# A change to a kernel

A Trainium2 kernel in raw Bass. Each change is traced through the code before it is run; then its result is given, and at the end why.

## The inputs

The reference program's inputs, by name, type and shape:

~~~text
dense_ctx: float32 [512, 16]
ids: int32 [512, 32]
tbl_0: float32 [1000, 128]
tbl_1: float32 [1250, 128]
tbl_2: float32 [1250, 128]
tbl_3: float32 [125000, 128]
tbl_4: float32 [12500, 128]
tbl_5: float32 [1000, 128]
tbl_6: float32 [12500, 128]
tbl_7: float32 [12500, 128]
tbl_8: float32 [12500, 128]
tbl_9: float32 [12500, 128]
tbl_10: float32 [1250, 128]
tbl_11: float32 [1000, 128]
tbl_12: float32 [1000, 128]
tbl_13: float32 [1000, 128]
tbl_14: float32 [1250, 128]
tbl_15: float32 [12500, 128]
tbl_16: float32 [1250, 128]
tbl_17: float32 [1250, 128]
tbl_18: float32 [1250, 128]
tbl_19: float32 [12500, 128]
tbl_20: float32 [12500, 128]
tbl_21: float32 [1000, 128]
tbl_22: float32 [1000, 128]
tbl_23: float32 [1000, 128]
tbl_24: float32 [1250, 128]
tbl_25: float32 [1250, 128]
tbl_26: float32 [1000, 128]
tbl_27: float32 [1000, 128]
tbl_28: float32 [1000, 128]
tbl_29: float32 [1250, 128]
tbl_30: float32 [1250, 128]
tbl_31: float32 [1250, 128]
W_top1: float32 [512, 512]
b_top1: float32 [512]
W_top2: float32 [512, 256]
b_top2: float32 [256]
W_top3: float32 [256, 1]
~~~

## The kernel

This version passes the check below. Parts that the changes do not touch are left out, as marked.

~~~python
import concourse.bass as bass
from concourse import mybir
from contextlib import ExitStack
P = 128
B, F, D = 512, 32, 128
ROWS = [1000, 1250, 1250, 125000, 12500, 1000, 12500, 12500, 12500, 12500, 1250, 1000, 1000, 1000,
        1250, 12500, 1250, 1250, 1250, 12500, 12500, 1000, 1000, 1000, 1250, 1250, 1000, 1000,
        1000, 1250, 1250, 1250]
PICK = 15
PICKED = sorted(range(F), key=lambda f: (ROWS[f], f))[:PICK]
GATHERED = [f for f in range(F) if f not in PICKED]
SLOTS = GATHERED + PICKED
GF = len(GATHERED)
KR = [-(-ROWS[f] // P) for f in PICKED]
# ... lines 15 to 36 stand in the diff
MORE = GF - 4 * TB
BANKS = 1 + BLK // SUB
NB = BLOCKS * BANKS
# ... lines 40 to 51 stand in the diff
H1, H2 = 512, 256
N1, N2 = H1 // P, H2 // P
PARTS = [(0, 2), (2, 3), (3, 4)]
def build(nc, row_ids, pick_ids, tables, lone, picked, context, w1, w2, small, y):
    f32, f32r, i32, i16 = mybir.dt.float32, mybir.dt.float32r, mybir.dt.int32, mybir.dt.int16
    ALU = mybir.AluOpType
    ACT = mybir.ActivationFunctionType
    ctx = ExitStack()
    with ctx:
        def sb(name, shape, dt):
            return ctx.enter_context(nc.sbuf_tensor(name, shape, dt))
        def pb(name):
            return ctx.enter_context(nc.psum_tensor(name, [P, B], f32))
        def sem(name):
            return ctx.enter_context(nc.semaphore(name))
        ident = sb("ident", [P, P], f32)
        id_sb = sb("id_sb", [P, 2, TILE0[NB]], i32)
        row_no = sb("row_no", [P, TILE0[NB]], i32)
        rows = sb("rows", [P, ROWS_HELD, TB, D], f32)
# ... lines 71 to 100 stand in the diff
                 [pick_ps[1][:, BLK * n:BLK * (n + 1)] for n in range(N2)],
                 [bank[:, 0:BLK] for bank in (dot_ps[1][1], dot_ps[0][0])]]
        y_ps = [pick_ps[0][0:1, 0:2 * BLK], pick_ps[0][0:1, 2 * BLK:3 * BLK], pick_ps[1][0:1, 0:BLK]]
        last_dot_ps = [dot_ps[1][1], dot_ps[0][1]]
# ... lines 105 to 111 stand in the diff
        weights_in = sem("weights_in")
        rows_in = [sem(f"rows_in{i}") for i in range(ROWS_HELD)]
        late_rows_in = sem("late_rows_in")
        stored = sem("stored")
        ident_ready = sem("ident_ready")
        own_rows_made = sem("own_rows_made")
        own_row_ready = sem("own_row_ready")
        row_no_ready = sem("row_no_ready")
        high_ready = sem("high_ready")
        low_ready = sem("low_ready")
        onehot_dve = sem("onehot_dve")
# ... lines 123 to 129 stand in the diff
        dots = sem("dots")
        dots_act = sem("dots_act")
        dots_dve = sem("dots_dve")
        dots_stored = [sem(f"dots_stored{r}") for r in range(BLOCKS)]
        pairs_in = [sem(f"pairs_in{r}") for r in range(BLOCKS)]
        h1_done = sem("h1_done")
        h1_act = sem("h1_act")
        h1_dve = sem("h1_dve")
        h2_done = sem("h2_done")
        h2_act = sem("h2_act")
        h2_dve = sem("h2_dve")
        y_done = sem("y_done")
# ... lines 142 to 149 stand in the diff
        def copy_dots(copy, grp, j):
            at = GRP // 4 * (grp % 2) + GRP // 8 * j
            return copy(dot_sb[:, grp // 2 % 2, :, at:at + GRP // 8],
                        dot_ps[grp % 2][j][:, :].rearrange("p (g c) -> p c g", c=2 * F))
        def dots_store(queue, r, s):
            queue.dma_start(dot_out[r][s, 0:F * F, :].rearrange("(a j) g -> a j g", j=F),
                            dot_sb[32 * s:32 * s + 32, r % 2, F * (s % 2):F * (s % 2) + F, :]
                            ).then_inc(dots_stored[r], 16)
        def pairs_load(queue, r, q):
            skewed = dot_out[r].rearrange("s (a x) g -> a s x g", x=F + 1)
            queue.dma_start(pairs[32 * q:32 * q + 32, r, :, :, :].rearrange("a s c g -> a s (c g)"),
                            skewed[:, :, 1 + PC * q:1 + PC * (q + 1), :].rearrange("a s c g -> a s (c g)")
                            ).then_inc(pairs_in[r], 16)
        def y_out(copy, r0, r1, sums):
            return copy(y_row[:, BLK * r0:BLK * r1].rearrange("p (r g s) -> p r s g", r=r1 - r0, s=4),
                        sums.rearrange("p (r s g) -> p r s g", r=r1 - r0, s=4))
        def copy_last_emb(copy, half):
            b0 = B - SUB + SUB // 2 * half
            return copy(emb[:, b0:b0 + SUB // 2, 0:4 * TB],
                        turn_ps[(NB - 1 + half) % 2][:, 0:2 * P].rearrange("p (b f) -> p b f", f=4 * TB))
        def copy_last_dots(copy, half):
            at = BLK // 4 - GRP // 8 + GRP // 16 * half
            return copy(dot_sb[:, LAST % 2, :, at:at + GRP // 16],
                        last_dot_ps[half][:, 0:B // 2].rearrange("p (g c) -> p c g", c=2 * F))
# ... lines 174 to 204 stand in the diff
                sp.wait_ge(dots_act, 2 * r + 2 + (r == LAST))
                sp.wait_ge(dots_dve, 2 * r + 2)
                for s in mine(r):
                    dots_store(sp, r, s)
            def block_in(r):
                sp.wait_ge(dots_stored[r], 64)
                for q in mine(r):
                    pairs_load(sp, r, q)
            def mine(r):
                return range(4 if r == 2 else 2)
            block_out(0)
            block_in(0)
            block_out(1)
            block_in(1)
            block_out(2)
            block_in(2)
            block_out(LAST)
            block_in(LAST)
            sp.wait_ge(y_copied, 3)
            sp.dma_start(y.rearrange("b o -> o b"), y_row[:, :]).then_inc(stored, 16)
            sp.wait_ge(stored, 16)
        @block.gpsimd
        def _(pool):
            for i, k in enumerate(STEPS):
                pool.iota(own_row_i[:, i, 0:k], [[1, k]], base=0, channel_multiplier=k).then_inc(own_rows_made, 1)
            pool.memset(ident[:, :], 0.0).then_inc(ident_ready, 1)
            pool.wait_ge(ident_ready, 1)
            pool.affine_select(out=ident[:, :], in_=ident[:, :], compare_op=ALU.not_equal, fill=1.0,
                               base=0, pattern=[[-1, P]], channel_multiplier=1).then_inc(ident_ready, 1)
            pool.wait_ge(row_ids_in, 16)
            for k in range(NB):
                if k == 1:
                    pool.wait_ge(row_no_ready, 1)
                if k >= ROWS_HELD:
                    pool.wait_ge(turned, k - ROWS_HELD + 1)
                for i in range(TILES[k]):
                    c = TILE0[k] + i
                    if pace(c) > 0:
                        pool.wait_ge(picked_done, pace(c))
                    one_table = k % BANKS == 0
                    pool.indirect_dma_start(
                        rows[:, k % ROWS_HELD, i, :], None, lone if one_table else tables,
                        bass.IndirectOffsetOnAxis(ap=id_sb[:, 0, c:c + 1] if one_table else row_no[:, c:c + 1], axis=0)
# ... lines 248 to 272 stand in the diff
            def dots_out(grp):
                dve.wait_ge(dots, 2 * grp + 2)
                if grp >= 4:
                    dve.wait_ge(dots_stored[grp // 2 - 2], 64)
                copy_dots(dve.tensor_copy, grp, 1).then_inc(dots_dve, 1)
            dve.wait_ge(own_rows_made, len(STEPS))
            for i, k in enumerate(STEPS):
                dve.tensor_copy(own_row[:, i, 0:k], own_row_i[:, i, 0:k]).then_inc(own_row_ready, 1)
            dve.wait_ge(row_ids_in, 16)
            dve.tensor_tensor(row_no[:, :], id_sb[:, 0, :], id_sb[:, 1, :].bitcast(f32), ALU.add).then_inc(row_no_ready, 1)
# ... lines 283 to 320 stand in the diff
                    last = relu(h1[:, n, BLK * r:BLK * (r + 1)], h1_ps[r][n], b1, n)
                last.then_inc(h1_dve, 1)
            for grp in range(GROUPS - 2):
                dots_out(grp)
            relu1(0)
            relu1(1)
            dots_out(GROUPS - 2)
            dve.wait_ge(turned, NB + 1)
            copy_last_emb(dve.tensor_copy, 1).then_inc(last_emb_dve, 1)
            dve.wait_ge(dots, 2 * GROUPS)
            copy_last_dots(dve.tensor_copy, 0).then_inc(dots_dve, 1)
            relu1(2)
            for part in (0, 1):
                dve.wait_ge(h2_done, part + 1)
                for n in range(N2):
                    last = relu(h2[:, n, samples(part)], h2_ps[part][n], b2, n)
                last.then_inc(h2_dve, 1)
            for n in (1, 3):
                dve.wait_ge(h1_done, BLOCKS + n)
                relu(h1[:, n, samples(2)], h1_ps[LAST][n], b1, n).then_inc(h1_dve, 1)
            dve.wait_ge(h2_done, 4)
            relu(h2[:, 1, samples(2)], h2_ps[2][1], b2, 1).then_inc(h2_dve, 1)
            dve.wait_ge(y_done, 2)
            y_out(dve.tensor_copy, 2, 3, y_ps[1]).then_inc(y_copied, 1)
        @block.scalar
        def _(act):
            def copy(out, in_):
# ... lines 348 to 377 stand in the diff
                if u == 0:
                    out = emb[:, BLK * r:BLK * (r + 1), 4 * TB:GF]
                    in_ = turn_ps[k % 2][:, 0:MORE * P].rearrange("p (f b) -> p b f", f=MORE)
                else:
                    b0 = BLK * r + SUB * (u - 1)
                    out = emb[:, b0:b0 + SUB, 0:4 * TB].rearrange("p b (i f) -> p i b f", i=TB)
                    in_ = turn_ps[k % 2][:, :].rearrange("p (i b f) -> p i b f", i=TB, f=4)
                copy(out, in_).then_inc(emb_ready, 1)
            def dots_out(grp):
                act.wait_ge(dots, 2 * grp + 1)
# ... lines 388 to 416 stand in the diff
                for s in (2, 3):
                    dots_store(act, r, s)
            def half_in(r):
                act.wait_ge(dots_stored[r], 64)
                for q in (2, 3):
                    pairs_load(act, r, q)
            emb_out(TURNED - 1)
            dots_out(0)
            dots_out(1)
            half_out(0)
            emb_out(TURNED)
            dots_out(2)
            dots_out(3)
            half_in(0)
            for k in range(TURNED + 1, NB - 5):
                emb_out(k)
            half_out(1)
            dots_out(4)
            dots_out(5)
            emb_out(NB - 5)
            emb_out(NB - 4)
            half_in(1)
            dots_out(6)
            emb_out(NB - 3)
            emb_out(NB - 2)
            dots_out(7)
            act.wait_ge(turned, NB)
            copy_last_emb(copy, 0).then_inc(emb_ready, 1)
            act.wait_ge(dots, 2 * GROUPS + 1)
            copy_last_dots(copy, 1).then_inc(dots_act, 1)
            act.wait_ge(dots_dve, GROUPS)
            act.wait_ge(dots_act, GROUPS + 1)
            for s in (2, 3):
                dots_store(act, LAST, s)
            act.wait_ge(dots_stored[LAST], 64)
            for q in (2, 3):
                pairs_load(act, LAST, q)
            for n in (0, 2):
                act.wait_ge(h1_done, BLOCKS + n)
                relu(h1[:, n, samples(2)], h1_ps[LAST][n], b1, n).then_inc(h1_act, 1)
            act.wait_ge(y_done, 1)
            y_out(copy, 0, 2, y_ps[0]).then_inc(y_copied, 1)
            act.wait_ge(h2_done, 3)
            relu(h2[:, 0, samples(2)], h2_ps[2][0], b2, 0).then_inc(h2_act, 1)
            act.wait_ge(y_done, 3)
# ... lines 462 to 484 stand in the diff
                    pe.wait_ge(emb_ready, k - 1)
                for i in range(TILES[k]):
                    last = pe.transpose(turn_ps[k % 2][:, i * P:(i + 1) * P], rows[:, k % ROWS_HELD, i, :], ident[:, :])
                last.then_inc(turned, 1)
            def last_turn(half):
                k = NB - 1
                if half:
                    pe.wait_ge(late_rows_in, 16 * TB // 2)
                else:
                    pe.wait_ge(rows_in[k % ROWS_HELD], 16 * (sum(TILES[k % ROWS_HELD:k + 1:ROWS_HELD]) - TB // 2))
                pe.wait_ge(emb_ready, k - 1 + half)
                for i in range(2):
                    last = pe.transpose(turn_ps[(k + half) % 2][:, i * P:(i + 1) * P],
                                        rows[:, k % ROWS_HELD, 2 * half + i, :], ident[:, :])
                last.then_inc(turned, 1)
            def dot(grp, j):
                r, half = divmod(2 * grp + j, BANKS - 1)
                pe.wait_ge(emb_ready, BANKS * r + half + 2)
                if grp >= 2:
                    if j == 0:
                        pe.wait_ge(dots_act, grp - 1)
                    else:
                        pe.wait_ge(dots_dve, grp - 1)
                dot_pairs(dot_ps[grp % 2][j], GRP * grp + GRP // 2 * j, GRP // 4)
            def dot_pairs(bank, b0, n):
                for i in range(n):
                    g, h = divmod(i, 2)
                    e = emb[:, b0 + 2 * i:b0 + 2 * i + 2, :].rearrange("p b f -> p (b f)")
                    out = bank[64 * h:64 * h + 64, 64 * g:64 * g + 64]
                    last = pe.matmul(out, e, e, start=True, stop=True, tile_position=(0, 64 * h))
                last.then_inc(dots, 1)
            def last_dot(half):
                if half:
                    pe.wait_ge(last_emb_dve, 1)
                    pe.wait_ge(dots_dve, GROUPS - 1)
                else:
                    pe.wait_ge(emb_ready, NB)
                    pe.wait_ge(dots_dve, GROUPS - 2)
                dot_pairs(last_dot_ps[half], B - SUB + SUB // 2 * half, GRP // 8)
            def dot_group(grp):
                dot(grp, 0)
                dot(grp, 1)
            def sum1(r, n):
                for c in range(PC):
                    last = pe.matmul(h1_ps[r][n], w1_sb[:, c, n * P:(n + 1) * P], pairs[:, r:r + 1, :, c, :],
                                     start=(c == 0), stop=(c == PC - 1))
                return last
            def layer1(r):
                pe.wait_ge(pairs_in[r], 64)
                for n in range(N1):
                    last = sum1(r, n)
                last.then_inc(h1_done, 1)
            def sum2(part, n, c):
                return pe.matmul(h2_ps[part][n], w2_sb[:, c, n * P:(n + 1) * P], h1[:, c, samples(part)],
                                 start=(c == 0), stop=(c == N1 - 1))
            def sum3(part):
                for c in range(N2):
                    last = pe.matmul(y_ps[part], w3[:, c:c + 1], h2[:, c, samples(part)],
                                     start=(c == 0), stop=(c == N2 - 1))
                return last
            pe.wait_ge(ident_ready, 2)
# ... lines 546 to 560 stand in the diff
                turn(k)
            dot_group(4)
            dot_group(5)
            turn(NB - 5)
            turn(NB - 4)
            dot(6, 0)
            pe.wait_ge(weights_in, 64)
            layer1(0)
            layer1(1)
            turn(NB - 3)
            turn(NB - 2)
            dot(6, 1)
            dot(7, 0)
            last_turn(0)
            pe.wait_ge(pairs_in[2], 64)
            pe.wait_ge(h1_dve, 1)
            sum1(2, 0)
            last_dot(0)
            last_turn(1)
            sum1(2, 1)
            last_dot(1)
            sum1(2, 2)
            sum1(2, 3).then_inc(h1_done, 1)
            pe.wait_ge(h1_dve, 2)
            pe.wait_ge(dots_act, GROUPS - 1)
            for n in range(N2):
                for c in range(N1):
                    last = sum2(0, n, c)
            last.then_inc(h2_done, 1)
            pe.wait_ge(h1_dve, 3)
            for n in range(N2):
                for c in range(N1):
                    last = sum2(1, n, c)
            last.then_inc(h2_done, 1)
            pe.wait_ge(pairs_in[LAST], 64)
            pe.wait_ge(emb_ready, NB)
            pe.wait_ge(dots_dve, GROUPS)
            pe.wait_ge(dots_act, GROUPS + 1)
            for n in range(N1):
                sum1(LAST, n).then_inc(h1_done, 1)
            pe.wait_ge(h2_dve, 2)
            sum3(0).then_inc(y_done, 1)
            for c in range(N1):
                if c % 2:
                    pe.wait_ge(h1_dve, BLOCKS + c // 2)
                else:
                    pe.wait_ge(h1_act, 1 + c // 2)
                for n in range(N2):
                    last = sum2(2, n, c)
                    if c == N1 - 1:
                        last.then_inc(h2_done, 1)
            pe.wait_ge(y_copied, 1)
            sum3(1).then_inc(y_done, 1)
            pe.wait_ge(h2_act, 1)
            pe.wait_ge(h2_dve, 3)
            sum3(2).then_inc(y_done, 1)
def layout(inputs):
    import numpy as np
    ids = np.asarray(inputs["ids"])
    tbl = [np.asarray(inputs[f"tbl_{f}"]) for f in range(F)]
    start = np.cumsum([0] + [ROWS[f] for f in GATHERED])[:GF].astype(np.float32)
    def by_gather(a):
        tiles = []
        for r in range(BLOCKS):
            of = a[BLK * r:BLK * (r + 1)]
            tiles += [of[:, f] for f in range(4 * TB, GF)]
            tiles += [of[SUB * u:SUB * (u + 1), 4 * i:4 * i + 4].reshape(P) for u in range(BLK // SUB) for i in range(TB)]
        tiles[-TB:] = [of[BLK - SUB + 8 * i:BLK - SUB + 8 * i + 8, 0:4 * TB].reshape(P) for i in range(TB)]
        return np.stack(tiles, axis=1)
    starts = by_gather(np.broadcast_to(start, (B, GF)))
    row_ids = np.stack([by_gather(ids[:, GATHERED]), starts.view(ids.dtype)], axis=1)
    order = np.arange(B).reshape(BLOCKS, BLK // 4, 4).transpose(0, 2, 1).reshape(B)
    context = np.asarray(inputs["dense_ctx"])[order].T.reshape(CTX, BLOCKS, 4, BLK // 4).transpose(1, 2, 0, 3)
    w_top1 = np.asarray(inputs["W_top1"])
    place = np.zeros((F, F), np.int64)
    iu, ju = np.triu_indices(F, k=1)
    place[iu, ju] = place[ju, iu] = np.arange(len(iu))
    w1 = np.zeros((F, PAIR_K, H1), w_top1.dtype)
    for a in range(F - 1):
        for k in range(PAIR_K):
            i, j = divmod((F + 1) * a + k + 1, F)
            w1[a, k] = w_top1[place[SLOTS[i], SLOTS[j]]]
    w1[F - 1] = w_top1[len(iu):]
    small = np.concatenate([np.asarray(inputs["b_top1"]).reshape(N1, P).T,
                            np.asarray(inputs["b_top2"]).reshape(N2, P).T,
                            np.asarray(inputs["W_top3"]).reshape(N2, P).T], axis=1)
    return {
        "row_ids": np.ascontiguousarray(row_ids),
        "pick_ids": np.ascontiguousarray(np.broadcast_to(
            np.ascontiguousarray(ids[:, PICKED].T).view(np.int16)[:, ::2], (P, PICK, B))),
        "tables": np.concatenate([tbl[f] for f in GATHERED[:4 * TB]]),
        "lone": tbl[GATHERED[4 * TB]],
        "picked": np.concatenate([np.pad(tbl[f], ((0, P * k - ROWS[f]), (0, 0))) for f, k in zip(PICKED, KR)]),
        "context": np.ascontiguousarray(context),
        "w1": np.ascontiguousarray(w1.reshape(F, 4, PC, H1).transpose(1, 0, 2, 3).reshape(P, PC, H1)),
# ... lines 656 to 658 left out
def kernel(**inputs):
# ... lines 660 to 665 left out
    y = nc.dram_tensor("y", (B, 1), mybir.dt.float32, kind="ExternalOutput").ap()
    build(nc, *aps, y)
    return run_bass_kernel_spmd(nc, [arrays], core_ids=[0]).results[0]["y"]
~~~

## The check

Each version is built for the chip and then run in the instruction-level simulator with its race detector on. The run must end, and the outputs must be finite and agree with the reference within bounds. A version can fail by a data race, a semaphore race, a deadlock, NaN or inf, wrong values, a read of memory that it has not written, or a refusal by the build. The simulator fills memory that was never written with NaN and refuses most reads of bytes that still belong to an earlier tile. The race detector takes semaphore waits and drains, with what follows from them, as order. Queue order serves between TensorE's matmuls and transposes, except in the row-tile case below; on another engine it does not order a compute instruction's write after an earlier compute instruction's read, whatever the distance. It also counts as data races, when nothing orders them, two engines on one PSUM bank and 32-partition quadrant, reads included; two matmuls from different row tiles of one tiling mode into one bank and quadrant; and two Pool instructions in which different Q7 cores both read or both write the same 16 partitions, the cores being counted from each operand's start partition. A wait on an engine's compute instruction covers its earlier compute instructions. Most reads of SBUF or PSUM bytes last written under another tensor's name are refused, padding included.

## Change 1, to the kernel above

~~~diff
--- before.py
+++ after.py
@@ -15,22 +15,27 @@
 KRMAX = max(KR)
 CHUNK0 = [sum(KR[:t]) for t in range(PICK + 1)]
 STEPS = sorted(set(KR))
+TEAMS = [[0]] + [[t, t + 1] for t in range(1, PICK, 2)]
+NT = len(TEAMS)
+KT = [KR[team[0]] for team in TEAMS]
+assert PICK % 2 and all(KR[t] == KT[g] for g, team in enumerate(TEAMS) for t in team)
+STEP0 = [sum(KT[:g]) for g in range(NT + 1)]
 PIECE = 2
 PIECES0 = KR[0] // PIECE
-LOW_CUT, HOT_CUT = [4, 4, 2], [3]
+LOW_CUT = [4, 4, 2]
 def cut(k, sizes):
     at = [0]
     while at[-1] < k:
         at.append(min(k, at[-1] + sizes[min(len(at), len(sizes)) - 1]))
     return list(zip(at[:-1], at[1:]))
-LOWS = [cut(KR[0], [PIECE])] + [cut(k, LOW_CUT) for k in KR[1:]]
-LOW0 = [sum(len(p) for p in LOWS[:t]) for t in range(PICK + 1)]
-BY_ACT = [2, 4, 5, 5, 5, 5, 5, 5, 5, 5, 5, 6, 6, 6, 6]
-HALF1 = KR[1] // 2
-TWOS = -(-PICK // 2)
-ACT0 = [sum(BY_ACT[:t]) for t in range(PICK + 1)]
-ACT_K0 = [KR[t] - BY_ACT[t] if t < 3 else 0 for t in range(PICK)]
-DVE_K0 = [0 if t < 3 else BY_ACT[t] for t in range(PICK)]
+LOWS = [cut(KT[0], [PIECE])] + [cut(k, LOW_CUT) for k in KT[1:]]
+LOW0 = [sum(len(p) * len(team) for p, team in zip(LOWS[:g], TEAMS[:g])) for g in range(NT + 1)]
+BY_ACT = [2, 3, 3, 3, 3, 3, 4, 4]
+ACT0 = [sum(BY_ACT[:g]) for g in range(NT + 1)]
+DVE0 = [STEP0[g] - ACT0[g] for g in range(NT + 1)]
+ACT_K0 = [KT[g] - BY_ACT[g] if g < 2 else 0 for g in range(NT)]
+DVE_K0 = [0 if g < 2 else BY_ACT[g] for g in range(NT)]
+SPLIT = 6
 GRP, BLK = 64, 128
 GROUPS, BLOCKS = B // GRP, B // BLK
 TB, SUB = 4, 32
@@ -40,12 +45,12 @@
 TILES = [TB if k % BANKS else MORE for k in range(NB)]
 TILE0 = [sum(TILES[:k]) for k in range(NB + 1)]
 TURNED = PICK - 1
-LAG = 2
-TABLES_HELD, IDS_HELD, HOT, ROWS_HELD = 3, 4, 16, 7
+HELD, HOT, ROWS_HELD = 2, 8, 7
 NARROW = max(BY_ACT)
 WARM = 2
 def pace(c):
-    return min(51 * c // 20 - 10, CHUNK0[PICK])
+    blocks = min(51 * c // 20 - 10, CHUNK0[PICK])
+    return blocks if blocks < KT[0] else (blocks + KT[0]) // 2
 CTX = 16
 PAIR_K = 16
 PC = F * PAIR_K // P
@@ -71,30 +76,31 @@
         emb = sb("emb", [P, B, F], f32)
         own_row_i = sb("own_row_i", [P, len(STEPS), KRMAX], i32)
         own_row = sb("own_row", [P, len(STEPS), KRMAX], f32)
-        pick_id = sb("pick_id", [P, IDS_HELD, B], i16)
-        home = sb("home", [P, 2, 2 * F, BLK // 4], f32)
-        table = home[:, :, :, :].rearrange("p i c g -> p (i c g)")[:, 0:TABLES_HELD * KRMAX * D].rearrange(
-            "p (t n) -> p t n", t=TABLES_HELD)
-        high = sb("high", [P, TABLES_HELD, KRMAX * D], f32r)
-        low = sb("low", [P, TABLES_HELD, KRMAX * D], f32r)
-        onehot = sb("onehot", [P, HOT, B], f32r)
-        narrow = sb("narrow", [P, 2, NARROW, B], mybir.dt.float16)
-        dot_sb = home
+        pick_id = sb("pick_id", [P, HELD * 2 * B], i16)
+        pick_ids_of = pick_id[:, :].rearrange("p (g t b) -> p g t b", g=HELD, t=2)
+        home = sb("home", [P, HELD * 2 * KRMAX * D], f32)
+        table = home[:, :].rearrange("p (g t n) -> p g t n", g=HELD, t=2)
+        high = sb("high", [P, HELD, 2, KRMAX * D], f32r)
+        low = sb("low", [P, HELD, 2, KRMAX * D], f32r)
+        onehot = sb("onehot", [P, HOT, 2, B], f32r)
+        late = sb("late", [P, HELD * NARROW * B], f32)
+        narrow = late[:, :].bitcast(mybir.dt.float16).rearrange("p (g n t b) -> p g n t b", g=HELD, n=NARROW, t=2)
+        dot_sb = home[:, 0:2 * 2 * F * (BLK // 4)].rearrange("p (i c g) -> p i c g", i=2, c=2 * F)
         pairs = sb("pairs", [P, BLOCKS, 4, PC, BLK // 4], f32)
         w1_sb = sb("w1_sb", [P, PC, H1], f32)
-        w2_sb = sb("w2_sb", [P, N1, H2], f32)
+        w2_sb = pick_id[:, :].bitcast(f32).rearrange("p (n h) -> p n h", n=N1)
         small_sb = sb("small_sb", [P, N1 + 2 * N2], f32)
-        h1 = sb("h1", [P, N1, B], f32)
-        h2 = sb("h2", [P, N2, B], f32)
-        y_row = sb("y_row", [1, B], f32)
+        h1 = late[:, 0:N1 * B].rearrange("p (n b) -> p n b", n=N1)
+        h2 = late[:, N1 * B:(N1 + N2) * B].rearrange("p (n b) -> p n b", n=N2)
+        y_row = late[0:1, (N1 + N2) * B:(N1 + N2 + 1) * B]
         b1 = small_sb[:, 0:N1]
         b2 = small_sb[:, N1:N1 + N2]
         w3 = small_sb[:, N1 + N2:N1 + 2 * N2]
         turn_ps = [pb(f"turn_ps{i}") for i in range(2)]
         free_ps = [pb(f"free_ps{i}") for i in range(2)]
         two_ps = [ctx.enter_context(nc.psum_tensor(f"two_ps{i}", [P, 2, B], f32)) for i in range(2)]
-        pick_ps = [two_ps[(TWOS - 1) % 2][:, i, :] for i in range(2)]
-        dot_ps = [free_ps, [two_ps[TWOS % 2][:, i, :] for i in range(2)]]
+        pick_ps = [two_ps[(NT - 1) % 2][:, i, :] for i in range(2)]
+        dot_ps = [free_ps, [two_ps[NT % 2][:, i, :] for i in range(2)]]
         h1_ps = [[pick_ps[r % 2][:, BLK * n:BLK * (n + 1)] for n in range(N1)] for r in range(BLOCKS - 1)]
         h1_ps += [[bank[:, 0:BLK] for bank in (turn_ps[0], turn_ps[1], dot_ps[0][1], dot_ps[1][0])]]
         h2_ps = [[dot_ps[0][0][:, 2 * BLK * n:2 * BLK * (n + 1)] for n in range(N2)],
@@ -105,7 +111,7 @@
         LAST = BLOCKS - 1
         dot_out = [nc.dram_tensor(f"dot_out{r}", (4, F * (F + 1), BLK // 4), f32).ap() for r in range(BLOCKS)]
         row_ids_in = sem("row_ids_in")
-        pick_ids_in = [sem(f"pick_ids_in{t}") for t in range(PICK)]
+        pick_ids_in = [sem(f"pick_ids_in{g}") for g in range(NT)]
         piece_in = [sem(f"piece_in{j}") for j in range(PIECES0)]
         table_in = [sem(f"table_in{t}") for t in range(PICK)]
         context_in = sem("context_in")
@@ -123,7 +129,9 @@
         narrow_ready = sem("narrow_ready")
         onehot_act = sem("onehot_act")
         picked_done = sem("picked_done")
+        picked_first = sem("picked_first")
         pick_emb_ready = sem("pick_emb_ready")
+        pick_emb_dve = sem("pick_emb_dve")
         turned = sem("turned")
         emb_ready = sem("emb_ready")
         last_emb_dve = sem("last_emb_dve")
@@ -142,8 +150,10 @@
         y_copied = sem("y_copied")
         def width(t):
             return KR[t] * D
-        def by_dve(t):
-            return CHUNK0[t] - ACT0[t]
+        def ids_load(queue, g):
+            team = TEAMS[g]
+            queue.dma_start(pick_ids_of[:, g % HELD, 0:len(team), :], pick_ids[:, team[0]:team[-1] + 1, :]
+                            ).then_inc(pick_ids_in[g], 16)
         def samples(part):
             r0, r1 = PARTS[part]
             return slice(BLK * r0, BLK * r1)
@@ -174,31 +184,33 @@
         block = ctx.enter_context(nc.Block())
         @block.sync
         def _(sp):
-            def ids_load(t):
-                if t >= IDS_HELD:
-                    sp.wait_ge(onehot_dve, by_dve(t - IDS_HELD + 1))
-                    sp.wait_ge(narrow_ready, ACT0[t - IDS_HELD + 1])
-                sp.dma_start(pick_id[:, t % IDS_HELD, :], pick_ids[:, t, :]).then_inc(pick_ids_in[t], 16)
-            def table_load(t):
-                if t >= TABLES_HELD:
-                    sp.wait_ge(low_ready, LOW0[t - TABLES_HELD + 1])
-                sp.dma_start(table[:, t % TABLES_HELD, 0:width(t)],
+            def table_load(g, i):
+                t = TEAMS[g][i]
+                if g >= HELD:
+                    sp.wait_ge(low_ready, LOW0[g - HELD + 1])
+                sp.dma_start(table[:, g % HELD, i, 0:width(t)],
                              picked[P * CHUNK0[t]:P * CHUNK0[t + 1], :].rearrange("(p k) d -> p (k d)", k=KR[t])
                              ).then_inc(table_in[t], 16)
             sp.dma_start(id_sb[:, :, :], row_ids).then_inc(row_ids_in, 16)
             first = picked[0:P * KR[0], :].rearrange("(p k) d -> p (k d)", k=KR[0])
             n = PIECE * D
             for j in range(PIECES0):
-                sp.dma_start(table[:, 0, n * j:n * (j + 1)], first[:, n * j:n * (j + 1)]).then_inc(piece_in[j], 16)
-            table_load(1)
-            for t in range(2, PICK):
-                ids_load(t)
-                table_load(t)
+                sp.dma_start(table[:, 0, 0, n * j:n * (j + 1)], first[:, n * j:n * (j + 1)]).then_inc(piece_in[j], 16)
+            table_load(1, 0)
+            table_load(1, 1)
+            for g in range(2, NT):
+                sp.wait_ge(onehot_dve, DVE0[g - HELD + 1])
+                sp.wait_ge(narrow_ready, ACT0[g - HELD + 1])
+                ids_load(sp, g)
+                table_load(g, 0)
+                table_load(g, 1)
             for r in range(BLOCKS):
                 sp.dma_start(dot_out[r][:, F * F:F * F + CTX, :], context[r]).then_inc(context_in, 16)
             sp.dma_start(small_sb[:, :], small).then_inc(weights_in, 16)
             for c in (0, 2):
                 sp.dma_start(w1_sb[:, c:c + 2, :], w1[:, c:c + 2, :]).then_inc(weights_in, 16)
+            sp.wait_ge(onehot_dve, DVE0[NT])
+            sp.wait_ge(narrow_ready, ACT0[NT])
             sp.dma_start(w2_sb[:, :, :], w2.rearrange("(c p) n -> p c n", p=P)).then_inc(weights_in, 16)
             sp.wait_ge(context_in, 16 * BLOCKS)
             def block_out(r):
@@ -248,25 +260,27 @@
                     ).then_inc(late_rows_in if k == NB - 1 and i >= TB // 2 else rows_in[k % ROWS_HELD], 16)
         @block.vector
         def _(dve):
-            def split_low(t, a, b):
-                at = t % TABLES_HELD
-                dve.tensor_tensor(low[:, at, a:b], table[:, at, a:b], high[:, at, a:b],
+            def split_low(g, i, k0, k1):
+                cols = slice(D * k0, D * k1)
+                dve.tensor_tensor(low[:, g % HELD, i, cols], table[:, g % HELD, i, cols], high[:, g % HELD, i, cols],
                                   ALU.subtract).then_inc(low_ready, 1)
-            def make_onehots(t, k0, k1):
-                i = STEPS.index(KR[t])
+            def make_onehots(g, k0, k1):
+                n = len(TEAMS[g])
                 for k in range(k0, k1):
-                    c = CHUNK0[t] + k
+                    c = STEP0[g] + k
                     if c >= HOT:
                         dve.wait_ge(picked_done, c - HOT + 1)
-                    dve.tensor_scalar(onehot[:, c % HOT, :], pick_id[:, t % IDS_HELD, :], own_row[:, i, k:k + 1], None,
+                    dve.tensor_scalar(onehot[:, c % HOT, 0:n, :], pick_ids_of[:, g % HELD, 0:n, :],
+                                      own_row[:, STEPS.index(KT[g]), k:k + 1], None,
                                       ALU.is_equal).then_inc(onehot_dve, 1)
-            def make_narrow(t):
-                i = STEPS.index(KR[t])
-                if t >= 2:
-                    dve.wait_ge(onehot_act, ACT0[t - 1])
-                for n in range(BY_ACT[t]):
-                    k = ACT_K0[t] + n
-                    dve.tensor_scalar(narrow[:, t % 2, n, :], pick_id[:, t % IDS_HELD, :], own_row[:, i, k:k + 1], None,
+            def make_narrow(g):
+                n = len(TEAMS[g])
+                if g >= HELD:
+                    dve.wait_ge(onehot_act, ACT0[g - HELD + 1])
+                for j in range(BY_ACT[g]):
+                    k = ACT_K0[g] + j
+                    dve.tensor_scalar(narrow[:, g % HELD, j, 0:n, :], pick_ids_of[:, g % HELD, 0:n, :],
+                                      own_row[:, STEPS.index(KT[g]), k:k + 1], None,
                                       ALU.is_equal).then_inc(narrow_ready, 1)
             def relu(out, sums, bias, n):
                 return dve.tensor_scalar(out, sums, bias[:, n:n + 1], 0.0, ALU.add, ALU.max)
@@ -283,38 +297,33 @@
             dve.wait_ge(own_row_ready, len(STEPS))
             dve.wait_ge(pick_ids_in[0], 16)
             for j in range(PIECES0):
-                make_onehots(0, PIECE * j, min(PIECE * (j + 1), KR[0] - BY_ACT[0]))
+                make_onehots(0, PIECE * j, min(PIECE * (j + 1), KT[0] - BY_ACT[0]))
                 if j == 1:
                     make_narrow(0)
                 dve.wait_ge(high_ready, j + 1)
-                split_low(0, PIECE * D * j, PIECE * D * (j + 1))
+                split_low(0, 0, PIECE * j, PIECE * (j + 1))
             dve.wait_ge(pick_ids_in[1], 16)
-            make_onehots(1, 0, 2)
             make_narrow(1)
-            dve.wait_ge(high_ready, PIECES0 + 1)
-            split_low(1, 0, D * HALF1)
-            make_onehots(1, 2, KR[1] - BY_ACT[1])
-            dve.wait_ge(high_ready, PIECES0 + 2)
-            split_low(1, D * HALF1, D * KR[1])
-            dve.wait_ge(pick_ids_in[2], 16)
-            make_narrow(2)
-            for t in range(2, PICK):
-                if 2 < t < PICK - 1:
-                    dve.wait_ge(pick_ids_in[t + 1], 16)
-                    make_narrow(t + 1)
-                dve.wait_ge(pick_ids_in[t], 16)
-                hots = cut(KR[t] - BY_ACT[t], HOT_CUT)
-                dve.wait_ge(high_ready, PIECES0 + 1 + t)
-                if t >= TABLES_HELD:
-                    dve.wait_ge(picked_done, CHUNK0[t - TABLES_HELD + 1])
-                for i in range(max(len(hots), len(LOWS[t]))):
-                    if i < len(LOWS[t]):
-                        split_low(t, D * LOWS[t][i][0], D * LOWS[t][i][1])
-                    if i < len(hots):
-                        make_onehots(t, DVE_K0[t] + hots[i][0], DVE_K0[t] + hots[i][1])
-                if t == 2:
-                    dve.wait_ge(pick_ids_in[3], 16)
-                    make_narrow(3)
+            for g in range(1, NT):
+                if 1 < g < NT - 1:
+                    dve.wait_ge(pick_ids_in[g + 1], 16)
+                    make_narrow(g + 1)
+                if g >= HELD:
+                    dve.wait_ge(picked_done, STEP0[g - HELD + 1])
+                own = KT[g] - BY_ACT[g]
+                pieces = [(i, k0, k1) for k0, k1 in LOWS[g] for i in range(2)]
+                for j, (i, k0, k1) in enumerate(pieces):
+                    if k0 == 0:
+                        dve.wait_ge(high_ready, PIECES0 + 2 * (g - 1) + i + 1)
+                    split_low(g, i, k0, k1)
+                    if j:
+                        n = len(pieces) - 1
+                        make_onehots(g, DVE_K0[g] + own * (j - 1) // n, DVE_K0[g] + own * j // n)
+                if g == 1:
+                    dve.wait_ge(pick_ids_in[2], 16)
+                    make_narrow(2)
+            dve.wait_ge(picked_done, STEP0[NT])
+            dve.tensor_copy(emb[:, BLK:B, F - 1], pick_ps[1][:, BLK:B]).then_inc(pick_emb_dve, 1)
             def relu1(r):
                 dve.wait_ge(h1_done, r + 1)
                 for n in range(N1):
@@ -348,30 +357,28 @@
                 return act.activation(out, in_, ACT.Copy)
             def relu(out, sums, bias, n):
                 return act.activation(out, sums, ACT.Relu, bias=bias[:, n:n + 1])
-            def split_high(t):
+            def split_high(g, i):
+                t = TEAMS[g][i]
                 act.wait_ge(table_in[t], 16)
-                if t >= TABLES_HELD:
-                    act.wait_ge(picked_done, CHUNK0[t - TABLES_HELD + 1])
-                at = t % TABLES_HELD
-                copy(high[:, at, 0:width(t)], table[:, at, 0:width(t)]).then_inc(high_ready, 1)
-            def make_onehots(t):
-                act.wait_ge(narrow_ready, ACT0[t + 1])
-                c0, n0 = CHUNK0[t] + ACT_K0[t], 0
-                while n0 < BY_ACT[t]:
+                if g >= HELD:
+                    act.wait_ge(picked_done, STEP0[g - HELD + 1])
+                copy(high[:, g % HELD, i, 0:width(t)], table[:, g % HELD, i, 0:width(t)]).then_inc(high_ready, 1)
+            def make_onehots(g):
+                act.wait_ge(narrow_ready, ACT0[g + 1])
+                c0, n0, nt = STEP0[g] + ACT_K0[g], 0, len(TEAMS[g])
+                while n0 < BY_ACT[g]:
                     at = (c0 + n0) % HOT
-                    n = min(BY_ACT[t] - n0, HOT - at)
+                    n = min(BY_ACT[g] - n0, HOT - at)
                     if c0 + n0 + n > HOT:
                         act.wait_ge(picked_done, c0 + n0 + n - HOT)
-                    act.activation(onehot[:, at:at + n, :], narrow[:, t % 2, n0:n0 + n, :], ACT.Copy).then_inc(onehot_act, n)
+                    act.activation(onehot[:, at:at + n, 0:nt, :], narrow[:, g % HELD, n0:n0 + n, 0:nt, :],
+                                   ACT.Copy).then_inc(onehot_act, n)
                     n0 += n
-            def pick_out(two):
-                t0, t1 = 2 * two, min(2 * two + 2, PICK)
-                act.wait_ge(picked_done, CHUNK0[t1])
-                copy(emb[:, :, GF + t0:GF + t1],
-                     two_ps[two % 2][:, 0:t1 - t0, :].rearrange("p t b -> p b t")).then_inc(pick_emb_ready, 1)
-            def pick_alone(t):
-                act.wait_ge(picked_done, CHUNK0[t + 1])
-                copy(emb[:, :, GF + t], two_ps[t // 2 % 2][:, t % 2, :]).then_inc(pick_emb_ready, 1)
+            def pick_out(g):
+                t0, n = TEAMS[g][0], len(TEAMS[g])
+                act.wait_ge(picked_done, STEP0[g + 1])
+                copy(emb[:, :, GF + t0:GF + t0 + n],
+                     two_ps[g % 2][:, 0:n, :].rearrange("p t b -> p b t")).then_inc(pick_emb_ready, 1)
             def emb_out(k):
                 act.wait_ge(turned, k + 1)
                 r, u = divmod(k, BANKS)
@@ -388,29 +395,32 @@
                 if grp >= 4:
                     act.wait_ge(dots_stored[grp // 2 - 2], 64)
                 copy_dots(copy, grp, 0).then_inc(dots_act, 1)
-            for t in range(2):
-                act.dma_start(pick_id[:, t, :], pick_ids[:, t, :]).then_inc(pick_ids_in[t], 16)
+            for g in range(2):
+                ids_load(act, g)
             for j in range(PIECES0):
                 act.wait_ge(piece_in[j], 16)
                 n = PIECE * D
-                copy(high[:, 0, n * j:n * (j + 1)], table[:, 0, n * j:n * (j + 1)]).then_inc(high_ready, 1)
+                copy(high[:, 0, 0, n * j:n * (j + 1)], table[:, 0, 0, n * j:n * (j + 1)]).then_inc(high_ready, 1)
             make_onehots(0)
-            act.wait_ge(table_in[1], 16)
-            for a, b in ((0, HALF1), (HALF1, KR[1])):
-                copy(high[:, 1, D * a:D * b], table[:, 1, D * a:D * b]).then_inc(high_ready, 1)
+            split_high(1, 0)
+            split_high(1, 1)
             make_onehots(1)
-            split_high(2)
-            for t in range(PICK):
-                if t + 2 < PICK:
-                    make_onehots(t + 2)
-                if t >= 2 * TWOS - 4:
-                    pick_alone(t)
-                elif t % 2:
-                    pick_out(t // 2)
-                if t >= LAG:
-                    emb_out(t - LAG)
-                if t + 3 < PICK:
-                    split_high(t + 3)
+            for g in range(1, NT):
+                if g + 1 < NT:
+                    split_high(g + 1, 0)
+                    split_high(g + 1, 1)
+                if g >= 2:
+                    emb_out(2 * g - 4)
+                pick_out(g - 1)
+                if g + 1 < NT:
+                    make_onehots(g + 1)
+                if g >= 2:
+                    emb_out(2 * g - 3)
+            act.wait_ge(picked_first, 1)
+            copy(emb[:, :, F - 2], pick_ps[0]).then_inc(pick_emb_ready, 1)
+            act.wait_ge(picked_done, STEP0[NT])
+            copy(emb[:, 0:BLK, F - 1], pick_ps[1][:, 0:BLK]).then_inc(pick_emb_ready, 1)
+            emb_out(2 * NT - 4)
             def half_out(r):
                 act.wait_ge(dots_act, 2 * r + 2)
                 act.wait_ge(dots_dve, 2 * r + 2)
@@ -462,23 +472,25 @@
             y_out(copy, 3, 4, y_ps[2]).then_inc(y_copied, 1)
         @block.tensor
         def _(pe):
-            def pick(t):
-                if t >= 4:
-                    pe.wait_ge(pick_emb_ready, t // 2 - 1)
-                at, out = t % TABLES_HELD, two_ps[t // 2 % 2][:, t % 2, :]
-                for k in range(KR[t]):
-                    c = CHUNK0[t] + k
-                    for i, (first, _) in enumerate(LOWS[t]):
-                        if k == first:
-                            pe.wait_ge(low_ready, LOW0[t] + i + 1)
-                    if 0 <= k - ACT_K0[t] < BY_ACT[t]:
-                        pe.wait_ge(onehot_act, ACT0[t] + k - ACT_K0[t] + 1)
-                    else:
-                        pe.wait_ge(onehot_dve, by_dve(t) + k - DVE_K0[t] + 1)
-                    pe.matmul(out, high[:, at, D * k:D * (k + 1)], onehot[:, c % HOT, :],
-                              start=(k == 0), stop=False)
-                    pe.matmul(out, low[:, at, D * k:D * (k + 1)], onehot[:, c % HOT, :],
-                              start=False, stop=(k == KR[t] - 1)).then_inc(picked_done, 1)
+            def step_waits(g, k):
+                for j, (first, _) in enumerate(LOWS[g]):
+                    if k == first:
+                        pe.wait_ge(low_ready, LOW0[g] + len(TEAMS[g]) * (j + 1))
+                if 0 <= k - ACT_K0[g] < BY_ACT[g]:
+                    pe.wait_ge(onehot_act, ACT0[g] + k - ACT_K0[g] + 1)
+                else:
+                    pe.wait_ge(onehot_dve, DVE0[g] + k - DVE_K0[g] + 1)
+            def row_block(g, i, k):
+                rows_of, hot = slice(D * k, D * (k + 1)), onehot[:, (STEP0[g] + k) % HOT, i, :]
+                out = two_ps[g % 2][:, i, :]
+                pe.matmul(out, high[:, g % HELD, i, rows_of], hot, start=(k == 0), stop=False)
+                return pe.matmul(out, low[:, g % HELD, i, rows_of], hot, start=False, stop=(k == KT[g] - 1))
+            def pick(g, k0, k1):
+                for k in range(k0, k1):
+                    step_waits(g, k)
+                    for i in range(len(TEAMS[g])):
+                        last = row_block(g, i, k)
+                    last.then_inc(picked_done, 1)
             def turn(k):
                 pe.wait_ge(rows_in[k % ROWS_HELD], 16 * sum(TILES[k % ROWS_HELD:k + 1:ROWS_HELD]))
                 if k >= 2:
@@ -546,15 +558,33 @@
             for i in range(WARM):
                 pe.matmul(turn_ps[1][:, 0:3 * P], ident[:, :], ident[:, :].unsqueeze(1).broadcast_to([P, 3, P]),
                           start=True, stop=True)
-            for t in range(PICK):
-                pick(t)
-                if t >= LAG:
-                    turn(t - LAG)
+            pick(0, 0, KT[0])
+            for g in range(1, NT - 1):
+                if g >= 2:
+                    pe.wait_ge(pick_emb_ready, g - 1)
+                pick(g, 0, KT[g] // 2)
+                if g >= 2:
+                    turn(2 * g - 3)
+                pick(g, KT[g] // 2, KT[g])
+                turn(2 * g - 2)
+            g = NT - 1
+            pe.wait_ge(pick_emb_ready, g - 1)
+            pick(g, 0, KT[g] // 2)
+            turn(2 * g - 3)
+            pick(g, KT[g] // 2, SPLIT)
+            for k in range(SPLIT, KT[g]):
+                step_waits(g, k)
+                last = row_block(g, 0, k)
+            last.then_inc(picked_first, 1)
+            for k in range(SPLIT, KT[g]):
+                row_block(g, 1, k).then_inc(picked_done, 1)
+            turn(2 * g - 2)
             turn(TURNED - 1)
-            pe.wait_ge(pick_emb_ready, TWOS + 1)
+            pe.wait_ge(pick_emb_ready, NT + 1)
             dot_group(0)
             turn(TURNED)
             dot_group(1)
+            pe.wait_ge(pick_emb_dve, 1)
             dot_group(2)
             dot_group(3)
             for k in range(TURNED + 1, NB - 5):
~~~

### Trace

1. The diff, in order.
   - Constants: TEAMS pairs the picked tables; KT, STEP0, LOW0, ACT0, DVE0, ACT_K0 and DVE_K0 are per team, and SPLIT is new.
   - HELD=2, HOT=8; `pace` is rescaled.
   - SBUF: `pick_id`, `home`, `high`, `low`, `onehot` get a team axis. `late` holds `narrow`, `h1`, `h2`, `y_row`; `w2_sb` becomes a view of `pick_id`; `dot_sb` a view of `home`.
   - Semaphores: `pick_ids_in` per team; new `picked_first`, `pick_emb_dve`.
   - SP: `ids_load`, `table_load` per team; the w2 load gets two waits.
   - DVE: team loops, and a final copy of `pick_ps[1][:, BLK:B]`.
   - ACT: team loops, and copies of `pick_ps[0]` and `pick_ps[1][:, 0:BLK]`.
   - PE: `step_waits`, `row_block`, a split last team, a wait on `pick_emb_dve`.

2. Constants by hand. Eleven tables have 1000 rows (KR 8) and four of 1250 follow (KR 10). TEAMS has 8 entries, KT=[8,8,8,8,8,8,10,10], and team 5 is [9,10], both 8, so the assert holds. STEP0=[0,8,16,24,32,40,48,58,68]. ACT0=[0,2,5,8,11,14,17,21,25]. DVE0=[0,6,11,16,21,26,31,37,43]. LOW0=[0,4,8,12,16,20,24,30,36].

3. Does SBUF fit? Bytes per partition:
   - ident 512, id_sb 544, row_no 272, rows 14336, emb 65536, the two own_row tensors 160: 81360.
   - pick_id 4096, home, high and low 20480 each: 146896.
   - onehot 32768, late 16384, pairs 8192, w1 8192, small 32: 212464.
   The old sum, with narrow 12288, w2 4096, h1 8192, h2 4096 and y_row 2048, is also 212464. The Trainium skill's SBUF page leaves about 208 KiB, so it fits, with about 300 bytes to spare.

4. Are the views sized right? `late` has 4096 floats; h1 2048, h2 1024 and y_row 512 end at 3584. As fp16 it has 8192 elements, equal to 2*4*2*512. `pick_id` has 2048 i16, or 1024 floats, equal to 4*256. `dot_sb` needs 4096 of home's 5120 floats. Each view keeps its tensor's name.

5. Do the later users of shared bytes wait? w2 waits `onehot_dve` 43 and `narrow_ready` 25, which are all DVE reads of `pick_id`. h1 writes follow `h1_done`, raised by PE after it has waited `onehot_act` up to 25, so ACT's narrow reads are over. `dot_sb` writes follow `dots`, after PE has waited `low_ready` 36, so every table read is over. Closed.

6. Are slots reused safely? Team 2's ids load waits DVE0[1]=6 and ACT0[1]=2; its table load waits `low_ready` 4. `split_high(2, i)` and the DVE both wait `picked_done` STEP0[1]=8 before writing high and low. Team 7 likewise waits STEP0[6]=48. Onehot step c waits `picked_done` c-7; ACT for team 2 waits 16+3-8=11, which frees slots 0 to 2. Safe.

7. Do the low counts meet PE's waits? Team 1's pieces run (0,0,4),(1,0,4),(0,4,8),(1,4,8), giving low_ready 5 to 8; `step_waits` at k=0 asks 4+2=6, at k=4 asks 8. Team 7 has six pieces, and k=8 asks 30+6=36. `high_ready` for team g member i is 4+2(g-1)+i+1, matching ACT's order. Onehots for g=1: own=5, n=3 give ranges 0-1, 1-3, 3-5; complete.

8. Can the queues deadlock?
   - First trip: ACT `make_onehots(1)` waits picked 8, all of team 0, whose inputs are already issued.
   - Middle: PE at g=3 `turn(3)` waits `emb_ready` 2, from `emb_out(1)` at the end of ACT's g=2. That follows `make_onehots(3)`, waiting picked 24+3-8=19, inside `pick(2, 0, 4)`.
   - Last: ACT `make_onehots(7)` waits picked 54, reached after `turn(9)`, which needs `emb_out(7)` from ACT's g=5. `turn(11)` needs `emb_out(9)` from ACT's g=6. `turn(12)` needs `emb_out(10)`, and `emb_out(12)` needs `turn(12)`.
   - `pace`: the cap is (128+8)//2=68, the total; for tile 38, the last of `turn(11)`, it is 47, below the 63 done then.
   No cycle appears.

9. PSUM during the teams. Each member has its own 2 KiB bank in `two_ps[g % 2]`, so interleaved accumulation groups never clear each other. PE waits `pick_emb_ready` g-1 before team g, so `pick_out(g-2)` has read its banks. Closed.

10. The last team. PE finishes member 13 (steps 6 to 9) and raises `picked_first`; then member 14's steps bring `picked_done` from 64 to 68. ACT reads `pick_ps[0]` after `picked_first`, while PE writes `pick_ps[1]`, another bank. That part is clean.

11. Who reads `pick_ps[1]`? DVE: `dve.wait_ge(picked_done, STEP0[NT])`, then `dve.tensor_copy(emb[:, BLK:B, F - 1], pick_ps[1][:, BLK:B])`. ACT: `act.wait_ge(picked_done, STEP0[NT])`, then `copy(emb[:, 0:BLK, F - 1], pick_ps[1][:, 0:BLK])`. `pick_ps[1]` is `two_ps[1][:, 1, :]`, 512 floats, one bank; columns 0-127 and 128-511 share it on all 128 partitions. Does a semaphore order the two reads? DVE raises `pick_emb_dve`, which only PE waits on, before `dot_group(2)`. ACT raises `pick_emb_ready`, which only PE waits on. ACT's preceding waits are `picked_first` and that same `picked_done` 68; the DVE's preceding work waits on nothing of ACT's copy. Nothing orders them.

12. Does disjointness of columns help? The Trainium skill's PSUM page states that ScalarE and VectorE reads in one bank and quadrant collide, disjoint columns included, with wrong data as a result. The race detector counts reads too. The emb writes are disjoint, but the bank is shared.

13. Remaining places. `pick_emb_ready` reaches 7+2=9=NT+1, matching PE's wait. Dot groups 0 and 1 use batches 0 to 127, written by ACT; later groups wait `pick_emb_dve`. `layer1` reuses `pick_ps` only after both.

14. Weighing: allocation, counts, slot reuse and progress all hold. The one fault is the pair of unordered reads of a single PSUM bank by ACT and DVE, both released by the same semaphore value. No wait on any schedule separates them, so a data race report, as a bank conflict, is forecast.

Verdict before the run: it fails with a data race (chance of passing: 4 in 100).

### Result

The version failed with a data race.

~~~text
PsumBankConflict: PSUM bank conflict (core 0): Activation READ(two_ps1) and the earlier DVE READ(two_ps1) both use PSUM bank 7, partitions 0-31, and nothing orders them: the earlier instruction is DVE instruction #108 and engine Activation is only synchronized with DVE instructions through #107.
Prior Instruction I-626 : DVE TensorCopy wait:S[picked_done]>=68 out=[dt.float32@emb_set+4127:[[16384, 128], [32, 384]]] in=[dt.float32@two_ps1_set+640:[[1024, 128], [1, 384]]]  update:S[pick_emb_dve]++1
Current Instruction I-793 : ACT Activation wait:S[picked_done]>=68 out=[dt.float32@emb_set+31:[[16384, 128], [32, 128]]] in=[dt.float32@two_ps1_set+512:[[1024, 128], [1, 128]], 0, 1, 0] func=ActivationFunctionType.Copy  update:S[pick_emb_ready]++1
~~~

## Trying a fix

Step 11 found this fault: I-626 is the DVE copy of `pick_ps[1][:, BLK:B]`, I-793 the ACT copy of `pick_ps[1][:, 0:BLK]`, both on bank 7 of `two_ps1` after `picked_done` 68. One read must wait for the other; DVE's result is needed later, by `dot_group(2)`.

~~~diff
--- before.py
+++ after.py
@@ -324,4 +324,5 @@
                     make_narrow(2)
             dve.wait_ge(picked_done, STEP0[NT])
+            dve.wait_ge(pick_emb_ready, NT + 1)
             dve.tensor_copy(emb[:, BLK:B, F - 1], pick_ps[1][:, BLK:B]).then_inc(pick_emb_dve, 1)
             def relu1(r):
~~~

`pick_emb_ready` reaches 7 + 2 = 9 = `NT + 1` only when ACT's copy of `pick_ps[1]` completes, so DVE reads the bank afterwards. ACT needs nothing from DVE after the team loop to get there: its waits are on `turned`, `picked_first` and `picked_done`, so no cycle forms. PE still waits for both copies before `layer1`. The remaining risk is a later fault among the shared views that the early stop hid. Chance of passing: 88 in 100.

The patched version passed the check.

The pass confirms that the added wait orders the two reads and that no second fault stops the simulator; the patched version was not run on a chip. The patch cures the fault. It gives up only the overlap of the two copies, and the split between ACT and DVE stays. A wait of ACT on `pick_emb_dve` before its copy would order them as well, but no run tested it.

## Why change 1 failed

The rule is the check's, and the PSUM page of the Trainium skill states it as well: two engines may not use one PSUM bank and 32-partition quadrant at once, reads included. Before the change ACT alone copied the picked rows out of PSUM, in `pick_out` and `pick_alone`, so no DVE copy of them stood beside it.

On a chip the outputs would be at risk where the reads overlap. The skill page reports `PSUM_COLLISION` for a ScalarE read with a VectorE read, disjoint columns too, and says that colliding readers mostly get wrong data.

The trace in hindsight. The forecast was right. Step 11 decided it, by finding one bank, the same wait value and no wait between DVE and ACT; step 12 added that disjoint columns still collide. Recounted and agreeing: `STEP0` ending in 68, `ACT0` in 25, `DVE0` in 43, `LOW0` in 36; the ACT waits 8, 11, 19 and 54; `pace` 47 for tile 38; `pick_emb_ready` 9. The pass of the patched version, which differs from the failing one by one wait, settles for the simulator the doubts closed in steps 3 to 10 and 13: space, the shared views, slot reuse and progress. The trace named no second fault, and the run showed none.

To carry over. When a change splits one PSUM evacuation between VectorE and ScalarE, check whether both halves lie in the same bank and quadrant. If so, look for a wait, direct or through another engine, that puts one read after the other; a shared wait on TensorE and disjoint columns do not order the reads.
